# A change to a kernel

A Trainium2 kernel in raw Bass. Each change is traced through the code before it is run; then its result is given, and at the end why.

## The inputs

From the reference program:

~~~python
kernel_name = 'mk_seq_postln_d2_jaxref_r8_89d953'
~~~

The reference program's inputs, by name, type and shape:

~~~text
L0_attn_x: float32 [32, 256, 128]
L0_attn_w_qkv: float32 [384, 128]
L0_attn_w_out: float32 [128, 128]
L0_attn_b_out: float32 [128]
L0_ffn_W_fc: float32 [512, 128]
L0_ffn_ln_w: float32 [512]
L0_ffn_ln_b: float32 [512]
L0_ffn_W_proj: float32 [128, 512]
L1_attn_ln_g: float32 [128]
L1_attn_ln_b: float32 [128]
L1_attn_W_kv: float32 [128, 256]
L1_attn_W_x: float32 [16, 16]
L1_attn_W_xa: float32 [16, 16]
L1_attn_W_out: float32 [128, 128]
L1_ffn_w_gate: int32 [384, 128]
L1_ffn_w_up: int32 [384, 128]
L1_ffn_w_down: int32 [128, 384]
~~~

## The kernel

This version passes the check below. Parts that the changes do not touch are left out, as marked.

~~~python
import numpy as np
import concourse.bass as bass
from concourse import mybir
from contextlib import ExitStack
FP32 = mybir.dt.float32
BF16 = mybir.dt.bfloat16
INT32 = mybir.dt.int32
ALU = mybir.AluOpType
ACT = mybir.ActivationFunctionType
AX = mybir.AxisListType
P = 128
D = 128
TOK = 256
TILES = TOK // P
HEADS = 16
HD = D // HEADS
PAIRS = HEADS // 2
# ... lines 18 to 21 left out
SLOTS = len(K_PART)
RUNS = ((0, 3), (3, 2), (5, 1))
HEAD_ROWS = SLOTS * HD
TILE_ROWS = 64
# ... lines 26 to 41 stand in the diff
class Batch:
    def __init__(self, half, odd):
        self.half, self.odd = half, odd
    def plus(self, k):
        n = self.odd + k
        return Batch(self.half + n // 2 if n // 2 else self.half, n % 2)
    def number(self):
        return self.half * 2 + self.odd if self.odd else self.half * 2
def wait(eng, sem, count):
    if isinstance(count, int) and count <= 0:
        return
    eng.wait_ge(sem, count)
def wait_apart(eng, sem, count):
    if not isinstance(count, int):
        count = eng.to_reg(count)
        eng.wait_ge(sem, 1)
    wait(eng, sem, count)
FIRST = 2
def wait_for_x(sp, before, writes, b):
    if isinstance(b.half, int):
        sp.wait_ge(before.sems["x_ready"], (b.number() + 1) * writes)
class Phase:
    def __init__(self, core, name):
        self.n, self.core, self.name = core.n, core, name
        self.functions, self.sems = {}, {}
    def sem(self, name):
        self.sems[name] = self.core.sem(f"{name}_{self.name}")
        return self.sems[name]
# ... lines 70 to 80 left out
    def loop(self):
        with self.eng.Fori(FIRST // 2, (self.n - 4) // 2) as half:
            self.step(Batch(half, 0), lambda k: True)
            self.step(Batch(half, 1), lambda k: True)
def times(i, k, n):
    if isinstance(i.half, int):
        return max(0, min(n, 2 * i.half + i.odd + k + 1))
    assert i.odd + k + 1 > -2, "a loop's first step is 2 or later, and no wait is for less than one"
    return i.half * 2 + (i.odd + k + 1)
def rope_tables():
    inv = (1.0 / 10000.0 ** (np.arange(0, HD, 2, dtype=np.float32) / HD)).astype(np.float32)
    angle = np.outer(np.arange(TOK, dtype=np.float32), inv).astype(np.float32)
    table = np.zeros((2, HD, PAIRS, 2, TOK), np.float32)
# ... lines 94 to 97 left out
class Core:
    def __init__(self, nc, ctx, n):
        self.nc, self.ctx, self.n = nc, ctx, n
        sb = self.sb
        self.bank = [ctx.enter_context(nc.psum_tensor(f"bank{k}", [P, BANK], FP32)) for k in range(8)]
        self.x_all = sb("x_all", [P, n, TILES, D])
# ... lines 104 to 119 left out
        self.mix = sb("mix", [P, HEADS, D])
# ... lines 121 to 123 left out
        self.zeros = sb("zeros", [P, TOK])
# ... lines 125 to 129 left out
    def sb(self, name, shape, dt=FP32):
        return self.ctx.enter_context(self.nc.sbuf_tensor(name, shape, dt))
    def sem(self, name):
        return self.ctx.enter_context(self.nc.semaphore(name))
def prepare(nc, core, w, ctx):
    bank = core.bank
    early, late = Phase(core, "early"), Phase(core, "late")
    def sb(name, shape, dt=FP32):
        return ctx.enter_context(nc.sbuf_tensor(name, shape, dt, side="right"))
# ... lines 139 to 141 left out
    raw_mix = sb("raw_mix", [1, HEADS * HEADS])
# ... lines 143 to 168 left out
    scaled_ready = late.sem("scaled_ready")
# ... lines 170 to 179 left out
    def _(sp):
# ... lines 181 to 185 left out
        to = core.x_all[:, :, :, :].rearrange("p b t d -> p (b t) d")
        tiles = core.n * TILES // core.x_all_loads
        for k in range(core.x_all_loads):
            sp.dma_start(to[:, k * tiles:(k + 1) * tiles, :], x[:, k * tiles:(k + 1) * tiles, :]).then_inc(core.x_all_loaded, 16)
# ... lines 190 to 204 left out
    def _(pool):
# ... lines 206 to 209 left out
        pool.memset(core.zeros[:, :], 0.0).then_inc(stacks_set, 1)
# ... lines 211 to 238 left out
    def _(dve):
# ... lines 240 to 243 left out
        mixed = bank[1][:, 128:384].rearrange("p (g h) -> p h g", h=HEADS)
# ... lines 245 to 253 left out
        dve.tensor_scalar(scaled[:, :, :, :].rearrange("p a c d -> p (a c d)"),
                          raw_int[:, :, :, :].rearrange("p a c d -> p (a c d)"), float(np.float32(1.0 / 127.0)), None,
                          ALU.mult).then_inc(scaled_ready, 1)
        dve.wait_ge(gamma_total, 1)
        dve.tensor_scalar(gamma[:, :], bank[0][:, 0:2], 1.0 / (4 * P * D), 1e-6,
                          ALU.mult, ALU.add).then_inc(gamma_step, 1)
        dve.wait_ge(gamma_step, 1)
        dve.tensor_scalar(bounds[:, 0, :], gamma[:, :], 0.5, None, ALU.mult).then_inc(gamma_step, 1)
        dve.tensor_scalar(bounds[:, 1, :], gamma[:, :], -0.5, None, ALU.mult).then_inc(gamma_step, 1)
# ... lines 263 to 266 left out
        for k, raw in enumerate((raw_fc, raw_proj)):
            dve.wait_ge(below_ready, k + 1)
            flat = raw[:, :, :].rearrange("p c d -> p (c d)")
            dve.scalar_tensor_tensor(flat, flat, bounds[:, 0, k:k + 1], below[:, k, :, :].rearrange("p c d -> p (c d)"),
                                     op0=ALU.is_gt, op1=ALU.subtract).then_inc(ternary_ready, 1)
        dve.wait_ge(ffn1_turned, 1)
        for k, to in enumerate((core.w1_gate, core.w1_up, core.w1_down)):
            dve.tensor_copy(to[:, :, :].rearrange("p c d -> p (c d)"), bank[(4, 5, 0)[k]][:, 0:3 * D])
# ... lines 275 to 287 left out
    def _(pe):
# ... lines 289 to 295 left out
        pe.wait_ge(scaled_ready, 1)
        pe.wait_ge(gamma_step, 1)
        for k in range(3):
            for c in range(3):
                last = pe.transpose(bank[(4, 5, 0)[k]][:, c * D:(c + 1) * D], scaled[:, k, c, :], core.ident[:, :])
        last.then_inc(ffn1_turned, 1)
        for k, raw in enumerate((raw_fc, raw_proj)):
            pe.wait_ge(ternary_ready, k + 1)
            for c in range(4):
                last = pe.transpose(bank[2 + k][:, c * D:(c + 1) * D], raw[:, c, :], core.ident[:, :])
            last.then_inc(ffn0_turned, 1)
    return early, late
def attention(nc, core, layer, banks, scratch, ctx, x_dram=None, before=None):
    n = core.n
    first = layer == 0
    sides = 2 if first else 1
# ... lines 312 to 318 stand in the diff
        return ctx.enter_context(nc.sbuf_tensor(f"{name}_{layer}", shape, dt))
    phase = Phase(core, f"attn{layer}")
    sem = phase.sem
    x_in = [sb(f"x_in{k}", [P, TILES, D]) for k in range(2)]
    x_t = [sb(f"x_t{k}", [P, TOK]) for k in range(2)]
    turned = sb("turned", [P, sides, 2, TOK]) if first else None
    exact = sb("exact", [P, sides, TOK])
    rest = sb("rest", [P, sides, TOK])
    parts = sb("parts", [P, 3, sides, TOK], BF16)
    shifts = sb("shifts", [P, TILES, 2, half_heads], BF16)
    shift_rows = [sb(f"shift_rows{k}", [half_heads, TOK], BF16) for k in range(2)]
    probs = sb("probs", [P, RING, TILES, TOK])
# ... lines 331 to 333 left out
    moments = sb("moments", [P, TILES, 2])
    shifted_var = sb("shifted_var", [P, TILES])
    rstd = sb("rstd", [P, TILES])
    o_t = sb("o_t", [P, TOK])
    if first:
        values = [sb(f"values{k}", [P, TILES, HEADS, VW]) for k in range(2)]
        heads_t = [sb(f"heads_t{k}", [P, groups, TOK]) for k in range(2)]
        recips = sb("recips", [P, 2, TILES, half_heads])
        o = sb("o", [P, TILES, D])
        x_v = sb("x_v", [P, TOK])
    else:
        v_in = sb("v_in", [P, TILES, D])
        values = [sb(f"values{k}", [P, TILES, HEADS, D + 1]) for k in range(2)]
        recips = sb("recips", [P, 2, TILES])
        o_even = [sb(f"o_even{k}", [P, TILES, D]) for k in range(2)]
# ... lines 349 to 354 stand in the diff
    xt_ready = sem("xt_ready")
    x_v_ready = sem("x_v_ready")
    qk_in_psum = sem("qk_in_psum")
    qk_taken = sem("qk_taken")
    exact_ready = sem("exact_ready")
    part0_ready = sem("part0_ready")
    rest_ready = sem("rest_ready")
# ... lines 362 to 367 left out
    v_taken = sem("v_taken")
    values_ready = sem("values_ready")
    max_in_psum = sem("max_in_psum")
    max_done = sem("max_done")
    shifts_in_psum = sem("shifts_in_psum")
    shift_rows_ready = sem("shift_rows_ready")
# ... lines 374 to 379 stand in the diff
    odd_added = sem("odd_added")
    heads_in_psum = sem("heads_in_psum")
    recips_ready = sem("recips_ready")
# ... lines 383 to 385 left out
    out_in_psum = sem("out_in_psum")
    added_ready = sem("added_ready")
    y_ready = sem("y_ready")
# ... lines 389 to 395 stand in the diff
    def _(sp):
        source = x_dram.rearrange("b (t p) d -> b p t d", p=P) if first else None
        def shift_rows_in(b, hf):
            wait_apart(sp, shift_rows_ready, b.number() * 2 + (hf + 1))
            for parity in range(2):
                row = parity * TILE_ROWS + SHIFT_ROW
                sp.dma_start(core.q_stack[b.odd][row:row + 1, 4 * hf:4 * hf + 4, :].rearrange("q r n -> q (r n)"),
                             shift_rows[hf][4 * parity:4 * parity + 4, :]).then_inc(shifted[hf], 16)
        def stack_in(b, i, on, hf):
            if on(0):
                wait_apart(sp, s_in_psum, i.number() * HEADS + half_heads * (hf + 1))
            prs = slice(4 * hf, 4 * hf + 4)
            for parity in range(2):
                for side, to in ((0, core.k_stack[b.odd][stack_rows(parity), prs, :]),
# ... lines 410 to 412 left out
                    sp.dma_start(to.rearrange("q r n -> q (r n)"), src).then_inc(stacked[hf], 16)
# ... lines 414 to 444 left out
    def _(pool):
        def add_bias(i):
            pool.wait_ge(core.x_all_loaded, 16 * core.x_all_loads)
            wait(pool, y_ready, times(i, -2, n))
            pool.tensor_tensor(added[:, :, :], core.x_all[:, i.plus(-1).number(), :, :],
                               core.b0_out[:, :].unsqueeze(1).broadcast_to([P, TILES, D]),
                               op=ALU.add).then_inc(added_ready, 1)
        def mix_values(i, t, k):
            if t == 0 and k == 0:
                pool.wait_ge(v_taken, times(i, 1, n))
                wait(pool, pv_done, times(i, -1, n) * HEADS)
            heads = slice(k * half_heads, (k + 1) * half_heads)
            pool.tensor_tensor(values[i.plus(1).odd][:, t, heads, 0:D], core.mix[:, heads, :],
                               v_in[:, t, :].unsqueeze(1).broadcast_to([P, half_heads, D]),
                               op=ALU.mult).then_inc(values_ready, 1)
        def add_odd(b, h):
            pool.wait_ge(scaled_ready, (b.number() * half_heads + (h + 1) // 2) * TILES)
            wait(pool, odd_added, b.number() * (half_heads - 1) + (h - 3) // 2)
            pool.tensor_tensor(o_odd[b.odd][:, :, :], o_odd[b.odd][:, :, :], scaled[:, h // 2 % 4, :, :],
                               op=ALU.add).then_inc(odd_added, 1)
        def add_both(b):
            pool.wait_ge(pv_taken, (b.number() + 1) * (half_heads * TILES))
            wait(pool, odd_added, (b.number() + 1) * (half_heads - 1))
            wait(pool, ot_in_psum, times(b, -1, n))
            pool.tensor_tensor(o[:, :, :], o_even[b.odd][:, :, :], o_odd[b.odd][:, :, :], op=ALU.add).then_inc(o_ready, 1)
# ... lines 470 to 477 stand in the diff
            if on(slots.split):
                split(i.plus(slots.split))
            if on(-1):
                norm_factor(i)
        def step1(i, on):
# ... lines 483 to 491 stand in the diff
                    split(i.plus(slots.split))
                if s in (4, 6, 8, 10) and on(1):
                    mix_values(i, (s - 4) // 4, s // 2 % 2)
        def split(b):
            zeros = core.zeros[:, :].unsqueeze(1).broadcast_to([P, sides, TOK])
            pool.wait_ge(qk_taken, times(b, 0, n) * sides)
            if first:
                pool.tensor_tensor(exact[:, :, :], turned[:, :, 0, :], turned[:, :, 1, :], op=ALU.add).then_inc(exact_ready, 1)
                pool.wait_ge(exact_ready, times(b, 0, n))
            wait(pool, parts_written, times(b, -1, n) * (32 * len(RUNS)))
            pool.tensor_tensor(parts[:, 0, :, :], exact[:, :, :], zeros, op=ALU.add).then_inc(part0_ready, 1)
            pool.wait_ge(part0_ready, times(b, 0, n))
            pool.tensor_tensor(rest[:, :, :], exact[:, :, :], parts[:, 0, :, :], op=ALU.subtract).then_inc(rest_ready, 1)
            pool.wait_ge(rest_ready, times(b, 0, n))
            pool.tensor_tensor(parts[:, 1, :, :], rest[:, :, :], zeros, op=ALU.add).then_inc(part1_ready, 1)
            pool.wait_ge(part1_ready, times(b, 0, n))
            pool.tensor_tensor(parts[:, 2, :, :], rest[:, :, :], parts[:, 1, :, :], op=ALU.subtract).then_inc(parts_ready, 1)
        return step0 if first else step1
    @phase.engine("scalar")
    def _(act):
        def shift_rows_out(b, hf):
            act.wait_ge(shifts_in_psum, b.number() * 2 + (hf + 1))
            wait(act, shifted[hf], b.number() * 32)
            act.activation(shift_rows[hf][:, :], m0[:, :].bitcast(BF16)[0:half_heads, 0:TOK], ACT.Copy).then_inc(shift_rows_ready, 1)
        def take_heads(b, g):
            act.wait_ge(pv_done, b.number() * groups + (g + 1))
            act.activation(heads_t[b.odd][:, g, :], pv[g % 2][:, 0:TOK], ACT.Copy).then_inc(pv_taken, 1)
        def scale_head(b, h):
            act.wait_ge(recips_ready, b.number() * HEADS + (h + 1))
            if h > 8:
                wait(act, odd_added, b.number() * (half_heads - 1) + (h - 9) // 2)
            else:
# ... lines 524 to 531 stand in the diff
                    shift_rows_out(i, 1)
                if s == 3 and first and on(-1):
                    take_heads(i.plus(-1), 3)
                if s == slots.v and on(1):
                    b = i.plus(1)
                    act.wait_ge(v_in_psum, times(i, 1, n))
                    if first:
                        wait(act, pv_done, times(i, -1, n) * groups)
                        act.activation(values[b.odd][:, :, :, 0:HD],
                                       m0[:, 0:TOK].rearrange("p (t h d) -> p t h d", t=TILES, d=HD),
                                       ACT.Copy).then_inc(v_taken, 1)
                    else:
                        wait(act, values_ready, times(i, 0, n) * (2 * TILES))
                        act.activation(v_in[:, :, :].rearrange("p t d -> p (t d)"), m0[:, 0:TOK], ACT.Copy).then_inc(v_taken, 1)
                if s in (7, 11, 15) and first and on(0):
                    take_heads(i, (s - 7) // 4)
                if s == slots.ot and on(-1):
                    act.wait_ge(ot_in_psum, times(i, -1, n))
                    act.activation(o_t[:, :], m1[:, 0:TOK], ACT.Copy).then_inc(ot_ready, 1)
                if s == slots.shifts0 and on(1):
                    shift_rows_out(i.plus(1), 0)
                if s == slots.xt and first and on(1):
                    act.activation(x_v[:, :], x_t[i.plus(1).odd][:, :], ACT.Copy).then_inc(x_v_ready, 1)
                if s == slots.xt and on(3):
                    b = i.plus(3)
                    act.wait_ge(xt_in_psum, times(i, 3, n))
                    if first:
                        wait(act, x_v_ready, times(i, 1, n))
                        act.activation(x_t[b.odd][:, :], m1[:, 0:TOK], ACT.Copy).then_inc(xt_ready, 1)
# ... lines 561 to 568 stand in the diff
                        wait(act, pv_done, i.number() * groups + (s // 4 - 1))
                    if not first:
                        wait(act, pv_done, i.number() * HEADS + (s + 1 - RING))
                    act.activation(probs[:, s % RING, :, :].rearrange("p t n -> p (t n)"), s2[s % 2][:, :], ACT.Exp,
                                   scale=scale).then_inc(exp_done, 1)
        return step
    @phase.engine("vector")
    def _(dve):
        def sum_head(b, h):
# ... lines 578 to 584 stand in the diff
                else:
                    dve.scalar_tensor_tensor(o_even[b.odd][:, t, :], part, recips[:, h % 2, t:t + 1],
                                             o_even[b.odd][:, t, :], op0=ALU.mult, op1=ALU.add).then_inc(pv_taken, 1)
        def heads_of(k):
            return (m0, m1)[k][:, :].rearrange("p (t h c) -> p t h c", t=TILES, c=VW)
# ... lines 590 to 592 left out
        def scale_heads(i, k):
            dve.wait_ge(recips_ready, times(i, -2, n) * 2 + (2 - k))
            dve.tensor_tensor(o[:, :, k * 64:(k + 1) * 64].rearrange("p t (h d) -> p t h d", d=HD),
                              heads_of(k)[:, :, :, 0:HD],
                              recips[:, k, :, :].unsqueeze(3).broadcast_to([P, TILES, half_heads, HD]),
                              op=ALU.mult).then_inc(o_ready, 1)
        def recip_head(b, h):
            dve.wait_ge(pv_done, b.number() * HEADS + (h + 1))
            if h % 2:
# ... lines 602 to 608 stand in the diff
            hf, col = h // half_heads, h % 2 * 4 + h // 2 % 4
            dve.wait_ge(max_in_psum, b.number() * HEADS + (s + 1))
            dve.tensor_reduce(shifts[:, :, hf, col], s1[s % 2][:, :].rearrange("p (t n) -> p t n", t=TILES),
                              op=ALU.max, axis=AX.X, negate=True).then_inc(max_done, 1)
        def step(i, on):
# ... lines 614 to 630 stand in the diff
                    side = int(s == slots.k)
                    dve.wait_ge(qk_in_psum, times(i, 2, n) * 2 + (side + 1))
# ... lines 633 to 642 stand in the diff
                    if first:
                        dve.wait_ge(added_ready, times(i, -1, n))
                    dve.wait_ge(out_in_psum, times(i, -1, n))
                    dve.tensor_tensor(y[:, :, :], m1[:, 0:TOK].rearrange("p (t d) -> p t d", t=TILES),
                                      added[:, :, :] if first else core.x_all[:, b.number(), :, :],
                                      op=ALU.add).then_inc(y_ready, 1)
                if s == slots.out + 1 and on(-1):
                    wait_apart(dve, y_ready, times(i, -1, n))
                    for t in range(TILES):
# ... lines 652 to 661 stand in the diff
                    for t in range(TILES):
                        dve.tensor_scalar(core.x_all[:, b.number(), t, :], y[:, t, :], moments[:, t, 0:1],
                                          rstd[:, t:t + 1], ALU.subtract, ALU.mult).then_inc(x_ready, 1)
        for v in values:
# ... lines 666 to 669 left out
        if first:
            for k, v in enumerate(values):
# ... lines 672 to 675 left out
    def _(pe):
        def shifts_turned(b, hf):
            pe.wait_ge(max_done, b.number() * HEADS + half_heads * (hf + 1))
            for t in range(TILES):
                last = pe.transpose(m0[:, :].bitcast(BF16)[0:half_heads, t * P:(t + 1) * P], shifts[:, t, hf, :],
                                    core.ident_bf[:, :])
            last.then_inc(shifts_in_psum, 1)
        def products_by_group(b, g, t):
            if t == 0:
                if g == 0:
                    pe.wait_ge(v_taken, b.number() + 1)
                pe.wait_ge(exp_done, b.number() * HEADS + 4 * (g + 1))
                wait(pe, pv_taken, b.number() * groups + (g - 1))
            for a in range(4):
                h = 4 * g + a
                last = pe.matmul(pv[g % 2][VW * a:VW * (a + 1), 0:TOK], values[b.odd][:, t, h, :],
                                 probs[:, h % RING, t, :], start=(t == 0), stop=(t == TILES - 1),
# ... lines 693 to 708 stand in the diff
                    pe.wait_ge(shifted[s // half_heads], i.number() * 32 + 32)
                wait(pe, exp_done, i.number() * HEADS + (s - 1))
            if on(1):
                b = i.plus(1)
                if s % half_heads == 0:
                    pe.wait_ge(stacked[s // half_heads], b.number() * 64 + 64)
                wait(pe, max_done, b.number() * HEADS + (s - 1))
            for t in range(TILES):
                tile = slice(t * P, (t + 1) * P)
                if on(0):
                    rows = stack_rows(s % 2, HEAD_ROWS + 1)
                    score = pe.matmul(s2[s % 2][:, t * TOK:(t + 1) * TOK], core.k_stack[i.odd][rows, s // 2, tile],
                                      core.q_stack[i.odd][rows, s // 2, :], start=True, stop=True)
                    if t == TILES - 1:
                        score.then_inc(s_in_psum, 1)
                if on(1):
                    h, b = s ^ 1, i.plus(1)
                    rows = stack_rows(h % 2)
                    score = pe.matmul(s1[s % 2][:, t * TOK:(t + 1) * TOK], core.q_stack[b.odd][rows, h // 2, tile],
                                      core.k_stack[b.odd][rows, h // 2, :], start=True, stop=True)
                    if t == TILES - 1:
# ... lines 730 to 742 stand in the diff
                    if first:
                        pe.wait_ge(x_v_ready, times(i, 1, n))
# ... lines 745 to 750 stand in the diff
                        last = pe.matmul(m0[:, t * P:(t + 1) * P], x_turned[:, t * P:(t + 1) * P], w_v,
                                         start=True, stop=True)
                    last.then_inc(v_in_psum, 1)
                if s in slots.heads and on(-1):
                    b = i.plus(-1)
                    k = slots.heads.index(s)
                    pe.wait_ge(pv_taken, times(i, -1, n) * groups)
                    if k == 0:
                        wait(pe, qk_taken, times(i, 3, n) * 2)
                        wait(pe, shift_rows_ready, times(i, 0, n) * 2)
                    else:
                        wait(pe, qk_taken, times(i, 3, n) * 2 - 1)
                        wait(pe, y_ready, times(i, -2, n))
                    for t in range(TILES):
                        for g in range(2):
                            last = pe.transpose((m0, m1)[k][:, (2 * t + g) * P:(2 * t + g + 1) * P],
                                                heads_t[b.odd][:, 2 * k + g, t * P:(t + 1) * P], core.ident[:, :])
                    last.then_inc(heads_in_psum, 1)
                if s == slots.ot and on(-1):
                    b = i.plus(-1)
                    if first:
# ... lines 772 to 778 stand in the diff
                    last.then_inc(ot_in_psum, 1)
                if s == slots.shifts0 and on(1):
                    if first:
                        wait(pe, o_ready, times(i, -1, n) * 2)
# ... lines 783 to 788 stand in the diff
                    pe.wait_ge(ot_ready, times(i, -1, n))
                    w_out = core.w0_out if first else core.w1_out
                    for t in range(TILES):
                        last = pe.matmul(m1[:, t * P:(t + 1) * P], o_t[:, t * P:(t + 1) * P], w_out[:, :],
                                         start=True, stop=True)
                    last.then_inc(out_in_psum, 1)
                if s == slots.xt and on(3):
                    b = i.plus(3)
# ... lines 797 to 802 stand in the diff
                if s in (slots.q, slots.k) and on(3):
                    b = i.plus(3)
                    side = int(s == slots.k)
                    if side == 0:
                        pe.wait_ge(xt_ready, times(i, 3, n))
                    else:
                        wait(pe, shift_rows_ready, times(i, 0, n) * 2)
                        wait(pe, v_taken, times(i, 0, n))
                        wait(pe, qk_taken, times(i, 2, n) * 2)
                    if first:
                        for v in range(2):
                            last = pe.matmul((m1, m0)[side][:, v * TOK:(v + 1) * TOK], core.w0_qk[:, side, v, :],
                                             x_t[b.odd][:, :], start=True, stop=True)
# ... lines 816 to 833 stand in the diff
    n = core.n
    chunks = 4
    xt_bank, out_bank = core.bank[0], core.bank[1]
    up_banks = (core.bank[2:4], core.bank[4:6])
    turn_banks = core.bank[6:8]
    def sb(name, shape, dt=FP32):
        return ctx.enter_context(nc.sbuf_tensor(f"{name}_f0", shape, dt, side="right"))
    phase = Phase(core, "ffn0")
    sem = phase.sem
# ... lines 843 to 860 left out
    y_ready = sem("y_ready")
    y_scaled_ready = sem("y_scaled_ready")
    x_ready = sem("x_ready")
    h_sems, y_sems = ({k: sem(f"{v}_{k}") for k in ("stats", "moments", "var", "rstd")} for v in "hy")
    @phase.engine("sync")
    def _(sp):
        def step(i, on):
            if on(4):
# ... lines 869 to 871 left out
                sp.dma_start(x_in[b.odd][:, :, :], core.x_all[:, b.number(), :, :]).then_inc(x_loaded[b.odd], 16)
        return step
    @phase.engine("gpsimd")
    def _(pool):
        def step(i, on):
            if on(2):
                pool.wait_ge(h_sems["moments"], times(i, 2, n) * TILES)
                pool.tensor_tensor(h_var[:, :], h_moments[:, :, 1], core.ln_shift[:, 0, :], op=ALU.add).then_inc(h_sems["var"], 1)
                pool.wait_ge(h_sems["var"], times(i, 2, n))
                pool.tensor_tensor(h_rstd[:, :], h_var[:, :], core.minus_half[:, 0, :], op=ALU.pow).then_inc(h_sems["rstd"], 1)
            if on(0):
                pool.wait_ge(y_sems["moments"], times(i, 0, n) * TILES)
                pool.tensor_tensor(y_scaled[:, :, :], y_moments[:, :, 1].unsqueeze(1).broadcast_to([P, 2, TILES]),
                                   core.ln_scale[:, :, :], op=ALU.mult).then_inc(y_scaled_ready, 1)
# ... lines 886 to 888 left out
                pool.tensor_tensor(y_rstd[:, :, :], y_var[:, :, :], core.minus_half[:, :, :], op=ALU.pow).then_inc(y_sems["rstd"], 1)
        return step
    @phase.engine("scalar")
    def _(act):
        def step(i, on):
            if on(3):
# ... lines 895 to 897 left out
                act.activation(x_t[b.odd][:, :], xt_bank[:, 0:TOK], ACT.Copy).then_inc(xt_ready, 1)
            if on(0):
                for c in range(chunks):
                    if c % 2 == 0:
                        act.wait_ge(turned_in_psum, times(i, -1, n) * 2 + (c // 2 + 1))
                    act.activation(h_t[:, c, :], turn_banks[c // 2][:, c % 2 * TOK:(c % 2 + 1) * TOK], ACT.Identity,
                                   scale=core.cols[:, c:c + 1], bias=core.cols[:, 4 + c:5 + c]).then_inc(h_t_ready, 1)
# ... lines 905 to 912 left out
    def _(dve):
        def step(i, on):
            late, last = i.plus(2), i.plus(-1)
            if on(2):
                wait_apart(dve, h_ready, times(i, 2, n) * TILES)
                wait_apart(dve, h_sems["moments"], times(i, 1, n) * TILES)
                for t in range(TILES):
                    dve.bn_stats(h_stats[:, t, :], h[late.odd][:, t, :]).then_inc(h_sems["stats"], 1)
            if on(0):
                dve.wait_ge(out_in_psum, times(i, 0, n))
                dve.tensor_tensor(y[i.odd][:, :, :], out_bank[:, 0:TOK].rearrange("p (t d) -> p t d", t=TILES),
                                  core.x_all[:, i.number(), :, :], op=ALU.add).then_inc(y_ready, 1)
            if on(2):
# ... lines 926 to 928 left out
                for t in range(TILES):
                    dve.bn_aggr(h_moments[:, t, :], h_stats[:, t, :]).then_inc(h_sems["moments"], 1)
            if on(0):
                wait_apart(dve, y_ready, times(i, 0, n))
                for t in range(TILES):
                    dve.bn_stats(y_stats[:, t, :], y[i.odd][:, t, :]).then_inc(y_sems["stats"], 1)
            if on(-1):
                dve.wait_ge(y_sems["rstd"], times(i, -1, n))
                dve.wait_ge(y_sems["moments"], times(i, -1, n) * TILES)
                for k, to in enumerate((core.x_all, core.xh_all)):
                    for t in range(TILES):
                        dve.tensor_scalar(to[:, last.number(), t, :], y[last.odd][:, t, :], y_moments[:, t, 0:1],
                                          y_rstd[:, k, t:t + 1], ALU.subtract, ALU.mult).then_inc(x_ready, 1)
            if on(0):
                wait_apart(dve, y_scaled_ready, times(i, -1, n))
                wait_apart(dve, x_ready, times(i, -1, n) * (2 * TILES))
                wait_apart(dve, y_sems["stats"], times(i, 0, n) * TILES)
                for t in range(TILES):
                    dve.bn_aggr(y_moments[:, t, :], y_stats[:, t, :]).then_inc(y_sems["moments"], 1)
            if on(2):
                dve.wait_ge(h_sems["rstd"], times(i, 2, n))
                dve.wait_ge(h_sems["moments"], times(i, 2, n) * TILES)
                for t in range(TILES):
                    dve.tensor_scalar(h[late.odd][:, t, :], h[late.odd][:, t, :], h_moments[:, t, 0:1], h_rstd[:, t:t + 1],
                                      ALU.subtract, ALU.mult).then_inc(h_norm_ready, 1)
        return step
    @phase.engine("tensor")
    def _(pe):
        def step(i, on):
            if on(3):
                b = i.plus(3)
                pe.wait_ge(x_loaded[b.odd], (b.half + 1) * 16)
                wait(pe, xt_ready, times(i, 2, n))
                for t in range(TILES):
                    last = pe.transpose(xt_bank[:, t * P:(t + 1) * P], x_in[b.odd][:, t, :], core.ident[:, :])
                last.then_inc(xt_in_psum, 1)
            if on(0):
                pe.wait_ge(h_norm_ready, times(i, 0, n) * TILES)
                wait(pe, h_t_ready, times(i, -1, n) * chunks)
                for k in range(2):
                    for c in range(2):
                        for t in range(TILES):
                            last = pe.transpose(turn_banks[k][:, (2 * c + t) * P:(2 * c + t + 1) * P],
                                                h[i.odd][:, t, (2 * k + c) * D:(2 * k + c + 1) * D],
                                                core.ident[:, :])
                    last.then_inc(turned_in_psum, 1)
# ... lines 975 to 981 left out
            if on(0):
                pe.wait_ge(h_t_ready, times(i, 0, n) * chunks)
                wait(pe, y_ready, times(i, -1, n))
                for t in range(TILES):
                    for c in range(chunks):
                        last = pe.matmul(out_bank[:, t * P:(t + 1) * P], h_t[:, c, t * P:(t + 1) * P],
                                         core.w0_proj[:, c, :], start=(c == 0), stop=(c == chunks - 1))
                last.then_inc(out_in_psum, 1)
        return step
    return phase
def ffn1(nc, core, out, before, ctx):
# ... lines 993 to 997 left out
    def sb(name, shape, dt=FP32):
        return ctx.enter_context(nc.sbuf_tensor(f"{name}_f1", shape, dt, side="right"))
    phase = Phase(core, "ffn1")
    sem = phase.sem
# ... lines 1002 to 1007 left out
    moments = sb("moments", [P, TILES, 2])
    var = sb("var", [P, TILES])
    rstd = sb("rstd", [P, TILES])
# ... lines 1011 to 1018 left out
    y_ready = sem("y_ready")
# ... lines 1020 to 1022 left out
    rstd_ready = sem("rstd_ready")
# ... lines 1024 to 1026 left out
    def _(sp):
        def step(i, on):
            if on(3):
# ... lines 1030 to 1032 left out
                sp.dma_start(x_in[b.odd][:, :, :], core.x_all[:, b.number(), :, :]).then_inc(x_loaded[b.odd], 16)
# ... lines 1034 to 1039 left out
    def _(pool):
        def step(i, on):
            if on(0):
                pool.wait_ge(moments_ready, times(i, 0, n) * TILES)
                pool.tensor_tensor(var[:, :], moments[:, :, 1], core.ln_shift[:, 0, :], op=ALU.add).then_inc(var_ready, 1)
                pool.wait_ge(var_ready, times(i, 0, n))
                pool.tensor_tensor(rstd[:, :], var[:, :], core.minus_half[:, 0, :], op=ALU.pow).then_inc(rstd_ready, 1)
        return step
    @phase.engine("scalar")
    def _(act):
        def step(i, on):
            if on(2):
# ... lines 1052 to 1054 left out
                act.activation(x_t[b.odd][:, :], xt_bank[:, 0:TOK], ACT.Copy).then_inc(xt_ready, 1)
# ... lines 1056 to 1063 left out
    def _(dve):
        def step(i, on):
            if on(-1):
                b = i.plus(-1)
                dve.wait_ge(rstd_ready, times(i, -1, n))
                dve.wait_ge(moments_ready, times(i, -1, n) * TILES)
                wait(dve, stored[b.odd], b.half * 16)
                for t in range(TILES):
                    dve.tensor_scalar(x_out[b.odd][:, t, :], y[:, t, :], moments[:, t, 0:1], rstd[:, t:t + 1],
                                      ALU.subtract, ALU.mult).then_inc(x_out_ready, 1)
            if on(1):
                b = i.plus(1)
                for c in range(chunks):
                    dve.wait_ge(gate_ready, times(i, 0, n) * chunks + (c + 1))
                    dve.tensor_tensor(h_t[b.odd][:, c, :], up_banks[b.odd][c][:, TOK:2 * TOK], gate[:, c, :],
                                      op=ALU.mult).then_inc(h_ready, 1)
# ... lines 1080 to 1093 left out
    def _(pe):
        def step(i, on):
            if on(2):
# ... lines 1097 to 1099 left out
                for t in range(TILES):
                    last = pe.transpose(xt_bank[:, t * P:(t + 1) * P], x_in[b.odd][:, t, :], core.ident[:, :])
# ... lines 1102 to 1110 left out
            if on(0):
                pe.wait_ge(h_ready, times(i, 0, n) * chunks)
                wait(pe, y_ready, times(i, -1, n))
                for t in range(TILES):
                    for c in range(chunks):
                        last = pe.matmul(out_bank[:, t * P:(t + 1) * P], h_t[i.odd][:, c, t * P:(t + 1) * P],
# ... lines 1117 to 1205 left out
        core = Core(nc, ctx, n)
# ... lines 1207 to 1250 left out
~~~

## The check

Each version is built for the chip and then run in the instruction-level simulator with its race detector on. The run must end, and the outputs must be finite and agree with the reference within bounds. A version can fail by a data race, a semaphore race, a deadlock, NaN or inf, wrong values, a read of memory that it has not written, or a refusal by the build. The simulator fills memory that was never written with NaN and refuses most reads of bytes that still belong to an earlier tile.

## Change 1, to the kernel above

~~~diff
--- before.py
+++ after.py
@@ -26,16 +26,17 @@
 SHIFT_ROW = HEAD_ROWS
 RING = 8
 VW = 32
+BESIDE = 2
 class Slots:
     def __init__(self, first):
         self.shifts1 = 2 if first else 1
-        self.shifts0 = 11 if first else 9
-        self.v = 14 if first else 4
+        self.shifts0 = 11 if first else 12
+        self.v = 14 if first else 2
         self.xt = 0 if first else 13
         self.q = 3 if first else 15
         self.k = 5 if first else None
         self.heads = (8, 6) if first else ()
-        self.ot = 11 if first else 7
+        self.ot = 11 if first else 8
         self.out = 13 if first else 10
         self.norm, self.norm_lag = (2, 2) if first else (15, 1)
         self.split = 3 if first else 2
@@ -312,7 +313,8 @@
     scale = float(1.0 / np.sqrt(np.float32(HD))) if first else 1.0
     half_heads = HEADS // 2
     b = [core.bank[k] for k in banks]
-    s1, s2, pv, m0, m1 = b[0:2], b[2:4], b[4:6], b[6], b[7]
+    s1, s2 = b[0:2], b[2:4]
+    pv, m0, m1 = (b[4:6], b[6], b[7]) if first else (b[4:7], b[7], b[7])
     groups = HEADS // 4
     slots = Slots(first)
     def sb(name, shape, dt=FP32):
@@ -349,6 +351,8 @@
         o_odd = [sb(f"o_odd{k}", [P, TILES, D]) for k in range(2)]
         scaled = sb("scaled", [P, 4, TILES, D])
         o = sb("o", [P, TILES, D])
+        minus_mean = sb("minus_mean", [P, TILES])
+        norm_shift = sb("norm_shift", [P, TILES])
     ones_ready = sem("ones_ready")
     x_loaded = [sem(f"x_loaded{k}") for k in range(2)]
     xt_in_psum = sem("xt_in_psum")
@@ -374,6 +378,7 @@
     shifted = [sem(f"shifted{k}") for k in range(2)]
     s_in_psum = sem("s_in_psum")
     exp_done = sem("exp_done")
+    half_done = sem("half_done")
     pv_done = sem("pv_done")
     pv_taken = sem("pv_taken")
     scaled_ready = sem("scaled_ready")
@@ -389,7 +394,15 @@
     stats_ready = sem("stats_ready")
     moments_ready = sem("moments_ready")
     rstd_ready = sem("rstd_ready")
+    minus_mean_ready = sem("minus_mean_ready")
+    norm_shift_ready = sem("norm_shift_ready")
     x_ready = sem("x_ready")
+    banked = [h for h in range(HEADS) if h != BESIDE]
+    def pv_bank(h):
+        return m0 if h == BESIDE else pv[banked.index(h) % len(pv)]
+    def head_before(b, h):
+        k = banked.index(h) - len(pv)
+        return (b.number() if k >= 0 else b.number() - 1) * half_heads + (banked[k] // 2 + 1), banked[k] % 2
     def stack_rows(parity, rows=HEAD_ROWS):
         return slice(parity * TILE_ROWS, parity * TILE_ROWS + rows)
     @phase.engine("sync")
@@ -470,8 +483,16 @@
         def norm_factor(i):
             pool.wait_ge(moments_ready, times(i, -1, n) * TILES)
             pool.tensor_tensor(shifted_var[:, :], moments[:, :, 1], core.ln_shift[:, 0, :], op=ALU.add).then_inc(var_ready, 1)
+            if not first:
+                wait(pool, x_ready, times(i, -2, n) * TILES)
+                pool.tensor_tensor(minus_mean[:, :], core.zeros[:, 0:TILES], moments[:, :, 0],
+                                   op=ALU.subtract).then_inc(minus_mean_ready, 1)
             pool.wait_ge(var_ready, times(i, -1, n))
             pool.tensor_tensor(rstd[:, :], shifted_var[:, :], core.minus_half[:, 0, :], op=ALU.pow).then_inc(rstd_ready, 1)
+            if not first:
+                pool.wait_ge(minus_mean_ready, times(i, -1, n))
+                pool.wait_ge(rstd_ready, times(i, -1, n))
+                pool.tensor_tensor(norm_shift[:, :], minus_mean[:, :], rstd[:, :], op=ALU.mult).then_inc(norm_shift_ready, 1)
         def step0(i, on):
             if on(-1):
                 add_bias(i)
@@ -483,9 +504,11 @@
             for s in range(HEADS):
                 if s == slots.out + 3 and on(-1):
                     norm_factor(i)
-                if s % 2 and s >= 5 and on(0):
-                    add_odd(i, s - 2)
+                if s % 2 and s >= 7 and on(0):
+                    add_odd(i, s - 4)
                 if s == 1 and on(-1):
+                    add_odd(i.plus(-1), HEADS - 3)
+                if s == 3 and on(-1):
                     add_odd(i.plus(-1), HEADS - 1)
                     add_both(i.plus(-1))
                 if s == 2 and on(slots.split):
@@ -524,8 +547,18 @@
                 wait(act, odd_added, b.number() * (half_heads - 1))
             for t in range(TILES):
                 to = o_odd[b.odd][:, t, :] if h == 1 else scaled[:, h // 2 % 4, t, :]
-                act.activation(to, pv[h % 2][:, t * (D + 1):t * (D + 1) + D], ACT.Copy,
+                act.activation(to, pv_bank(h)[:, t * (D + 1):t * (D + 1) + D], ACT.Copy,
                                scale=recips[:, h % 2, t:t + 1]).then_inc(scaled_ready, 1)
+        def norm(b):
+            act.wait_ge(rstd_ready, b.number() + 1)
+            act.wait_ge(norm_shift_ready, b.number() + 1)
+            for t in range(TILES):
+                act.activation(core.x_all[:, b.number(), t, :], y[:, t, :], ACT.Identity, scale=rstd[:, t:t + 1],
+                               bias=norm_shift[:, t:t + 1]).then_inc(x_ready, 1)
+        def take_qk(i):
+            act.wait_ge(qk_in_psum, times(i, 3, n))
+            wait(act, rest_ready, times(i, 2, n))
+            act.activation(exact[:, 0, :], m1[:, 0:TOK], ACT.Copy).then_inc(qk_taken, 1)
         def step(i, on):
             for s in range(HEADS):
                 if s == slots.shifts1 and on(0):
@@ -561,8 +594,12 @@
                     else:
                         act.activation(x_t[b.odd][:, :], m1[:, 0:TOK], ACT.Identity, scale=core.cols[:, 8:9],
                                        bias=core.cols[:, 9:10]).then_inc(xt_ready, 1)
-                if not first and s % 2 == 0 and on(0 if s > 2 else -1):
-                    scale_head(i if s > 2 else i.plus(-1), (s - 3) % HEADS)
+                if not first and s % 2 and on(0 if s > 4 else -1):
+                    scale_head(i if s > 4 else i.plus(-1), (s - 4) % HEADS)
+                if not first and s == slots.q and on(3):
+                    take_qk(i)
+                if not first and s == slots.norm and on(-1):
+                    norm(i.plus(-1))
                 if on(0):
                     act.wait_ge(s_in_psum, i.number() * HEADS + (s + 1))
                     if first and s % 4 == 0:
@@ -578,7 +615,7 @@
             dve.wait_ge(recips_ready, b.number() * HEADS + (h + 1))
             wait(dve, pv_taken, (b.number() * half_heads + h // 2) * TILES)
             for t in range(TILES):
-                part = pv[h % 2][:, t * (D + 1):t * (D + 1) + D]
+                part = pv_bank(h)[:, t * (D + 1):t * (D + 1) + D]
                 if h == 0:
                     dve.tensor_scalar(o_even[b.odd][:, t, :], part, recips[:, h % 2, t:t + 1], None,
                                       ALU.mult).then_inc(pv_taken, 1)
@@ -602,7 +639,7 @@
                 wait(dve, scaled_ready, (b.number() * half_heads + h // 2) * TILES)
             else:
                 wait(dve, pv_taken, (b.number() * half_heads + h // 2) * TILES)
-            sums = pv[h % 2][:, 0:TILES * (D + 1)].rearrange("p (t c) -> p t c", t=TILES)[:, :, D]
+            sums = pv_bank(h)[:, 0:TILES * (D + 1)].rearrange("p (t c) -> p t c", t=TILES)[:, :, D]
             dve.reciprocal(recips[:, h % 2, :], sums).then_inc(recips_ready, 1)
         def max_of_head(b, s):
             h = s ^ 1
@@ -614,17 +651,13 @@
             for s in range(HEADS):
                 if s in slots.heads and on(-1):
                     recip_heads(i, slots.heads.index(s))
+                if not first and on(0 if s >= 4 else -1):
+                    b, h = (i, s - 4) if s >= 4 else (i.plus(-1), s + HEADS - 4)
+                    recip_head(b, h)
+                    if h % 2 == 0:
+                        sum_head(b, h)
                 if on(1):
-                    if first:
-                        max_of_head(i.plus(1), s)
-                    elif s % 2 == 0:
-                        max_of_head(i.plus(1), s)
-                        max_of_head(i.plus(1), s + 1)
-                if not first and s % 2 == 0 and on(0 if s >= 2 else -1):
-                    b, h = (i, s - 2) if s >= 2 else (i.plus(-1), s + HEADS - 2)
-                    recip_head(b, h)
-                    sum_head(b, h)
-                    recip_head(b, h + 1)
+                    max_of_head(i.plus(1), s)
                 if s in slots.heads and on(-1):
                     scale_heads(i, slots.heads.index(s))
                 if first and s in (slots.q, slots.k) and on(3):
@@ -633,10 +666,6 @@
                     wait(dve, exact_ready, times(i, 2, n))
                     dve.tensor_tensor(turned[:, side, :, :], (m1, m0)[side][:, :].rearrange("p (v n) -> p v n", v=2),
                                       core.rope[:, :, :], op=ALU.mult).then_inc(qk_taken, 1)
-                if not first and s == slots.q and on(3):
-                    dve.wait_ge(qk_in_psum, times(i, 3, n))
-                    wait(dve, rest_ready, times(i, 2, n))
-                    dve.tensor_copy(exact[:, 0, :], m1[:, 0:TOK]).then_inc(qk_taken, 1)
                 if s == slots.out and on(-1):
                     b = i.plus(-1)
                     wait(dve, x_ready, times(i, -2, n) * TILES)
@@ -652,10 +681,12 @@
                         dve.bn_stats(stats[:, t, :], y[:, t, :]).then_inc(stats_ready, 1)
                 if s == slots.out + 2 and on(-1):
                     wait_apart(dve, var_ready, times(i, -2, n))
+                    if not first:
+                        wait_apart(dve, minus_mean_ready, times(i, -2, n))
                     wait_apart(dve, stats_ready, times(i, -1, n) * TILES)
                     for t in range(TILES):
                         dve.bn_aggr(moments[:, t, :], stats[:, t, :]).then_inc(moments_ready, 1)
-                if s == slots.norm and on(-slots.norm_lag):
+                if first and s == slots.norm and on(-slots.norm_lag):
                     b = i.plus(-slots.norm_lag)
                     dve.wait_ge(rstd_ready, times(b, 0, n))
                     dve.wait_ge(moments_ready, times(b, 0, n) * TILES)
@@ -693,16 +724,39 @@
                                  skip_group_check=True)
             if t == TILES - 1:
                 last.then_inc(pv_done, 1)
-        def products_of_head(b, h):
+        def half_of_products(b, h, half, q, t):
+            rows = slice(half * TILE_ROWS, (half + 1) * TILE_ROWS)
+            return pe.matmul(pv_bank(h)[:, q * (D + 1):(q + 1) * (D + 1)], probs[rows, h % RING, t, q * P:(q + 1) * P],
+                             values[b.odd][rows, t, h, :], start=(half == 0 and t == 0),
+                             stop=(half == 1 and t == TILES - 1), skip_group_check=True)
+        def lower_half_waits(b, h):
             if h == 0:
                 pe.wait_ge(values_ready, (b.number() + 1) * (2 * TILES))
             pe.wait_ge(exp_done, b.number() * HEADS + (h + 1))
-            wait(pe, scaled_ready if h % 2 else pv_taken, (b.number() * half_heads + h // 2) * TILES)
+            if h == BESIDE:
+                pe.wait_ge(shift_rows_ready, (b.number() + 1) * 2)
+                pe.wait_ge(v_taken, times(b, 1, n))
+            else:
+                count, odd = head_before(b, h)
+                wait(pe, scaled_ready if odd else pv_taken, count * TILES)
+        def products(i, on, s):
+            lower = (i if s >= 2 else i.plus(-1), (s - 2) % HEADS) if on(0 if s >= 2 else -1) else None
+            upper = (i if s >= 3 else i.plus(-1), (s - 3) % HEADS) if on(0 if s >= 3 else -1) else None
+            if lower:
+                lower_half_waits(*lower)
+            if upper:
+                pe.wait_ge(half_done, upper[0].number() * HEADS + (upper[1] + 1))
             for q in range(TILES):
                 for t in range(TILES):
-                    last = pe.matmul(pv[h % 2][:, q * (D + 1):(q + 1) * (D + 1)], probs[:, h % RING, t, q * P:(q + 1) * P],
-                                     values[b.odd][:, t, h, :], start=(t == 0), stop=(t == TILES - 1))
-            last.then_inc(pv_done, 1)
+                    last = q == t == TILES - 1
+                    if lower:
+                        product = half_of_products(*lower, 0, q, t)
+                        if last:
+                            product.then_inc(half_done, 1)
+                    if upper:
+                        product = half_of_products(*upper, 1, q, t)
+                        if last:
+                            product.then_inc(pv_done, 1)
         def scores(i, on, s):
             if on(0):
                 if s % half_heads == 0:
@@ -730,13 +784,12 @@
                         score.then_inc(max_in_psum, 1)
         def step(i, on):
             for s in range(HEADS):
-                if not first and s % 2 == 0:
-                    scores(i, on, s)
-                    scores(i, on, s + 1)
                 if s == slots.shifts1 and on(0):
                     pe.wait_ge(shift_rows_ready, i.number() * 2 + 1)
                     if first:
                         wait(pe, v_taken, times(i, 0, n))
+                    else:
+                        wait(pe, qk_taken, times(i, 2, n))
                     shifts_turned(i, 1)
                 if s == slots.v and on(1):
                     b = i.plus(1)
@@ -745,6 +798,7 @@
                         wait(pe, shift_rows_ready, b.number() * 2 + 1)
                     else:
                         wait(pe, shift_rows_ready, times(i, 0, n) * 2)
+                        wait(pe, qk_taken, times(i, 2, n))
                     x_turned = x_v if first else x_t[b.odd]
                     w_v = core.w0_v[:, :] if first else core.w1_kv[:, 1, :]
                     for t in range(TILES):
@@ -772,7 +826,9 @@
                         pe.wait_ge(o_ready, times(i, -1, n) * 2)
                     else:
                         pe.wait_ge(o_ready, times(i, -1, n))
-                        wait(pe, qk_taken, times(i, 2, n))
+                        if on(0):
+                            wait(pe, pv_taken, (i.number() * half_heads + (BESIDE // 2 + 1)) * TILES)
+                        wait(pe, v_taken, times(i, 1, n))
                         wait(pe, y_ready, times(i, -2, n))
                     for t in range(TILES):
                         last = pe.transpose(m1[:, t * P:(t + 1) * P], o[:, t, :], core.ident[:, :])
@@ -783,6 +839,7 @@
                         wait(pe, qk_taken, times(i, 3, n) * 2)
                     else:
                         wait(pe, v_taken, times(i, 1, n))
+                        wait(pe, y_ready, times(i, -1, n))
                     wait(pe, shift_rows_ready, times(i, 0, n) * 2)
                     shifts_turned(i.plus(1), 0)
                 if s == slots.out and on(-1):
@@ -797,6 +854,8 @@
                     pe.wait_ge(x_loaded[b.odd], (b.half + 1) * 16)
                     wait(pe, y_ready, times(i, -2 if first else -1, n))
                     wait(pe, qk_taken, times(i, 2, n) * sides)
+                    if not first and on(1):
+                        pe.wait_ge(shift_rows_ready, i.plus(1).number() * 2 + 1)
                     for t in range(TILES):
                         last = pe.transpose(m1[:, t * P:(t + 1) * P], x_in[b.odd][:, t, :], core.ident[:, :])
                     last.then_inc(xt_in_psum, 1)
@@ -816,18 +875,14 @@
                     else:
                         last = pe.matmul(m1[:, 0:TOK], core.w1_qk[:, :], x_t[b.odd][:, :], start=True, stop=True)
                     last.then_inc(qk_in_psum, 1)
-                if first:
-                    scores(i, on, s)
+                scores(i, on, s)
                 if first:
                     if s in (1, 2) and on(-1):
                         products_by_group(i.plus(-1), 3, s - 1)
                     if s >= 5 and s % 4 in (1, 2) and on(0):
                         products_by_group(i, (s - 5) // 4, s % 4 - 1)
-                elif s >= 2:
-                    if on(0):
-                        products_of_head(i, s - 2)
-                elif on(-1):
-                    products_of_head(i.plus(-1), s + HEADS - 2)
+                else:
+                    products(i, on, s)
         return step
     return phase
 def ffn0(nc, core, before, ctx):
~~~

### Trace

1. The hunks in order.
- Slots: `BESIDE = 2`. In layer 1, shifts0 moves to 12, v to 2 and ot to 8.
- Banks: layer 1 gets `pv` = b[4:7], and m0 and m1 are both b[7].
- New SBUF `minus_mean` and `norm_shift`, [P, 2] fp32 each. New semaphores `half_done`, `minus_mean_ready`, `norm_shift_ready`. New helpers `pv_bank` and `head_before`.
- Pool: `norm_factor` also forms -mean*rstd. `add_odd` runs two steps later, and `add_both` is at s=3.
- ACT: `scale_head` on odd s for head s-4; new `take_qk` (s=15) and `norm` (s=15).
- DVE: one recip per step for head s-4, a sum on even heads, one max per step. The qk copy and the layer-1 norm are removed.
- PE: `products_of_head` becomes `half_of_products`, split by key rows 0-63 and 64-127. Waits on bank 7 are altered, and scores are one per step.

2. Bank rotation. `banked` = [0,1,3,4,...,15], 15 heads over 3 banks, so the rotation closes each batch. Head 3 has k = 2-3 = -1, so `banked[-1]` = 15 and the count is (b-1)*8+8 on `scaled_ready`. Head 4 has k=0: head 0, b*8+1 on `pv_taken`. Head 0 has k=-3: head 13, (b-1)*8+7 on `scaled_ready`; for b=0 that is -1 and `wait` skips it. Each names the last reader of its bank: the odd head's ACT scale follows the DVE recip through `recips_ready`, and the even head's sum follows its recip. The reuse is ordered.

3. Is bank 7 ordered among all its users? PE order in one step i is shifts1 (s=1), v (2), head 2 (4 and 5), ot (8), out (10), shifts0 (12), xt (13), qk (15).
- shifts1 waits `qk_taken` times(i,2), batch i+2's qk, issued in step i-1.
- v waits `shift_rows_ready` (i+1)*2.
- Head 2 waits that and `v_taken` times(b,1).
- ot waits `pv_taken` (i*8+2)*2, which head 2's sum reaches, and `v_taken`.
- out waits `ot_ready`; shifts0 waits `y_ready` times(i,-1); xt waits `shift_rows_ready` 2(i+1)+1; qk waits `xt_ready`.
At i=0, `on(-1)` is false, so ot is skipped; does shifts0 then overtake head 2's reader? At s=11, lower head 9 has k=5, head 6, and waits `pv_taken` (0+4)*2 = 8, which includes head 2's sum. That closes it. For i=-1, v waits `qk_taken` 2, and shifts0 waits `v_taken` 1.

4. Two row tiles into one bank? Within `products`, lower writes `pv_bank(h)` and upper `pv_bank(h-1)`. For h=2 these are bank 7 and pv[1]; for h=3, pv[2] and bank 7; neighbours always differ. Upper h comes one step after lower h, behind `pe.wait_ge(half_done, upper[0].number() * HEADS + (upper[1] + 1))`, and `half_done` sits on the last lower matmul. So the two tiles never write one bank together.

5. Do the partial sums survive between the halves? The start flag is `start=(half == 0 and t == 0)`, with loops q outer and t inner. The output is [128, 129] at columns q*129, both q in one 2 KiB bank (258 fp32 columns), M = 128, so all four quadrants. By hand for head 0, bank pv[0]:
- s=2, half 0, q=0 t=0: start. The bits of the bank clear, then columns 0-128 are written with bits set. q=0 t=1: adds.
- half 0, q=1 t=0: start again, same bank and quadrants. q=1 t=1: adds.
- s=3, half 1: four matmuls, all with start False.
The Trainium skill's PSUM page says that a first_mm matmul clears the bits over its whole 2 KiB bank on the quadrants it writes, and that a second group's first_mm makes the first group's next unflagged matmul overwrite its partial sum, with no error. So q=1's start clears the bits of columns 0-128 while q=0's group is still open.

6. Following that on: at s=3, half 1, q=0, t=0 finds the bits clear and overwrites the lower-half sum; t=1 adds. Columns 0-128 hold keys 64-127 and 192-255 only. q=1 is whole, because no start follows in that bank until the next head. The upper matmuls of the other head cannot restore anything, being in another bank. The old code ran q=0 to its stop before q=1 began, so its second start harmed nothing. `products_by_group` also has several groups open, but at `VW * a` partitions, one quadrant each, so its clears stay apart. `skip_group_check=True` does not alter the flags.

7. The damage downstream: column 128 carries the sums read by `recip_head`, and it is overwritten alike. Query tokens 0-127 therefore get a softmax normalised over half of the keys. It is finite, with no zero divisor, for all 16 heads and every batch. The attention term for half of the tokens uses 128 keys instead of 256, and passes into `y`, the norm and ffn1. This is not a rounding-size change.

8. Does a deadlock come first? DVE at s waits `pv_done` for head s-4, which PE posts at s-1. ACT at odd s waits `recips_ready` for head s-4, from DVE step s. PE lower at s waits `exp_done` for head s-2. Scores at s wait `exp_done` and `max_done` of s-2. PE at s=4 waits `v_taken` from ACT s=2. ot at s=8 waits `o_ready`, from Pool s=3, which needs `pv_taken` of head 14 (DVE s=2) and `odd_added` of head 15 (ACT s=3). All point backwards.

9. Norm and qk on ACT. `norm` waits `rstd_ready` and `norm_shift_ready`; `y` is reached through moments and stats. Pool's `wait(pool, x_ready, times(i, -2, n) * TILES)` guards `minus_mean`, and stands before the `rstd` and `norm_shift` rewrites too. DVE's `wait_apart(dve, minus_mean_ready, ...)` guards `moments`, and its `x_ready` wait at slots.out guards `y`. `take_qk` waits `rest_ready`, the last readers of `exact` being `part0` and `rest`. ACT reads of PSUM into SBUF and Pool work on SBUF are legal. `core.zeros` is memset in `prepare`; the lines joining it to this phase are left out.

10. Rings. `probs[s % 8]` is rewritten after `pv_done` reaches s-7, that is after head s-8's upper half. `scaled` slots: head 11 waits `odd_added` b*7+1, head 3's addition. `values` waits `pv_done` of the whole batch i-1. These hold.

11. Weighing: no race or deadlock was found in the printed lines. The written-bit loss of steps 5 and 6 is certain on every schedule, because the order lies within PE's own program. It raises no error, so the forecast is finite outputs outside the bounds.

Verdict before the run: it gives wrong values (chance of passing: 6 in 100).

### Result

The version produced NaN or inf.

~~~text
NonfiniteError: recips_1 has 1 nonfinite elements, 0.78125%
~~~

## Trying a fix

Steps 5 and 6 found the fault, and step 7 wrongly excluded a zero divisor. In `recips_1`, the one nonfinite element, 0.78125% of 128 rows, is likely the reciprocal of a query row's upper-half sum that underflowed to zero after its lower half was lost.

~~~diff
--- before.py
+++ after.py
@@ -728,5 +728,5 @@
             rows = slice(half * TILE_ROWS, (half + 1) * TILE_ROWS)
             return pe.matmul(pv_bank(h)[:, q * (D + 1):(q + 1) * (D + 1)], probs[rows, h % RING, t, q * P:(q + 1) * P],
-                             values[b.odd][rows, t, h, :], start=(half == 0 and t == 0),
+                             values[b.odd][rows, t, h, :], start=(half == 0 and q == 0 and t == 0),
                              stop=(half == 1 and t == TILES - 1), skip_group_check=True)
         def lower_half_waits(b, h):
~~~

Only the head's first matmul now clears the bank. The first `q == 1` matmul finds its columns' bits clear and overwrites; every later one adds, so both column blocks keep all 256 keys. No wait or allocation moves. The remaining risk is a race in the reused bank 7 or in a left-out line that the NaN stop hid; the recounted waits there hold. Chance of passing: 85 in 100.

The patched version passed the check.

The pass confirms that the second start in the bank was the fault; it does not show how small the sum was, and the patched version was not run on a chip. The patch cures the fault and gives up nothing: the halves by key rows, the three-bank rotation and bank 7 for `BESIDE` stay. It adds no wait. No other matmul whose flags are printed needs the same mending.

## Why change 1 failed

By the PSUM page of the Trainium skill, a first_mm matmul clears the bits of the whole 2 KiB bank on the quadrants it writes, and a matmul without it overwrites where the bit is clear. Before the change, each column group ran to its stop before the next start. By that page a chip loses the partial sums as well, with no error (not run).

The trace in hindsight. Step 7 went wrong, after steps 5 and 6 had found the lost sums correctly. It asserted "It is finite, with no zero divisor, for all 16 heads and every batch", without testing how small a sum over half of the keys can be. Step 11 built its forecast of finite outputs on that.

Two printed lines speak against the assertion. The reduction `op=ALU.max, axis=AX.X, negate=True` runs over every key, so only the full sum is sure to contain the largest term. And `scale = float(1.0 / np.sqrt(np.float32(HD))) if first else 1.0` puts no further shrinking on the layer-1 scores inside the exponential, so gaps large enough to underflow are not excluded. A divisor that can reach zero, followed at once by a reciprocal, made a nonfinite value the outcome to weigh before wrong values.

The bank rotation, the bank 7 waits and the wait counts in steps 2, 3, 8 and 10 agree with the printed code on recount, and the patched version passed with them unaltered.

To carry over. When matmul groups on different columns of one PSUM bank stay open together on the same 32-partition quadrants, give the start only to the first matmul issued there, or on trn2 zero the region first and give it to none. Groups in different quadrants of the bank may each have their own start. If a lost partial sum feeds a softmax reciprocal, check whether the remaining keys must still include the one that set the maximum.
